# A change to a kernel

A Trainium2 kernel in Tile for eight cores. Each change is traced through the code before it is run; then its result is given, and at the end why.

## The inputs

From the reference program:

~~~python
kernel_name = 'mk_seq_preln_d2_jaxref_r4_dcb6ec'
~~~

The reference program's inputs, by name, type and shape, before any split over the cores:

~~~text
L0_attn_x: bfloat16 [16, 512, 256]
L0_attn_Wqkv: bfloat16 [256, 768]
L0_attn_Wout: bfloat16 [256, 256]
L0_ffn_Wr: bfloat16 [8, 256]
L0_ffn_br: bfloat16 [8]
L0_ffn_Wl1: bfloat16 [8, 256, 1024]
L0_ffn_bl1: bfloat16 [8, 1024]
L0_ffn_Wl2: bfloat16 [8, 512, 256]
L0_ffn_bl2: bfloat16 [8, 256]
L0_ffn_biases_N: bfloat16 [8]
L1_attn_Wq: bfloat16 [256, 256]
L1_attn_bq: bfloat16 [256]
L1_attn_Wk: bfloat16 [256, 256]
L1_attn_bk: bfloat16 [256]
L1_attn_Wv: bfloat16 [256, 256]
L1_attn_bv: bfloat16 [256]
L1_attn_Wo: bfloat16 [256, 256]
L1_attn_bo: bfloat16 [256]
L1_ffn_weight: bfloat16 [256, 256]
~~~

## The kernel

This version passes the check below. Parts that the changes do not touch are left out, as marked.

~~~python
import numpy as np
import ml_dtypes
from concourse import mybir
BF = mybir.dt.bfloat16
F32 = mybir.dt.float32
AF = mybir.ActivationFunctionType
ALU = mybir.AluOpType
AX = mybir.AxisListType
T = 512
NT = 4
D = 256
H = 16
E = 8
LIM = 60.0
LAG = 2
def input_shard_spec():
    return {"L0_attn_x": (("core_a", "core_b", "hbm"), None, None)}
def _tables():
    t = np.arange(T, dtype=np.float64)
    half = 8
# ... lines 21 to 32 left out
    ident = np.eye(128)
# ... lines 34 to 38 left out
    dup = np.kron(np.eye(4), np.block([[i16, i16], [i16, i16]]))
# ... lines 40 to 43 left out
def kernel(tc, ins, outs):
# ... lines 45 to 49 left out
    PE, DVE, ACT, POOL, SP = nc.tensor, nc.vector, nc.scalar, nc.gpsimd, nc.sync
    from contextlib import ExitStack
    with ExitStack() as st:
        cp = st.enter_context(tc.sbuf_pool(name="const", bufs=1))
        wk = st.enter_context(tc.sbuf_pool(name="work", bufs=2))
        ps_mm = st.enter_context(tc.psum_pool(name="psmm", bufs=8))
        def mmt(shape, dt=F32):
            return ps_mm.tile(shape, dt, name="mm", tag="mm")
        def rows(name, ap):
            return ap.rearrange("(k p) n -> p k n", p=128)
        xin = [cp.tile([128, NT, D], BF, name=f"xin{s}") for s in range(2)]
# ... lines 61 to 65 left out
        w1 = [cp.tile([128, 2, 1024], BF, name=f"w1_{e}") for e in range(E)]
        w2 = [cp.tile([128, 4, D], BF, name=f"w2_{e}") for e in range(E)]
# ... lines 68 to 72 left out
        bl2 = cp.tile([E, D], BF, name="bl2")
# ... lines 74 to 101 left out
        for e in range(2, E):
            SP.dma_start(out=w1[e][:], in_=ins["L0_ffn_Wl1"][e].rearrange("(k p) n -> p k n", p=128))
            SP.dma_start(out=w2[e][:], in_=ins["L0_ffn_Wl2"][e].rearrange("(k p) n -> p k n", p=128))
        ident, M12, M121, dup, ind = bt[:, 0:128], bt[:, 128:384], bt[:, 128:512], bt[:, 512:640], bt[:, 640:644]
        ind8 = bt[:, 644:652]
        M1, M2121 = bt[:, 128:256], bt[:, 256:512]
        ones16 = cp.tile([H, 1], F32, name="ones16")
        DVE.memset(ones16[:], 1.0)
        ok0 = cp.tile([8, 2], F32, name="ok0")
        ok = cp.tile([H, 2], F32, name="ok")
        flag = cp.tile([1, 1], mybir.dt.int32, name="flag")
        ones_r = cp.tile([1, 128], BF, name="ones_r")
        DVE.memset(ones_r[:], 1.0)
        nhalf = cp.tile([128, NT], F32, name="nhalf")
# ... lines 116 to 138 stand in the diff
                    DVE.bn_stats(st6[:, i], self.xs[:, tp * 2 + i])
                for i in range(2):
                    DVE.bn_aggr(self.mv[:, tp * 2 + i], st6[:, i])
# ... lines 142 to 156 stand in the diff
                tabq = tabk = ft[:, 0]
# ... lines 158 to 189 stand in the diff
                    POOL.tensor_tensor(sq[:, w], src[:, c], src[:, c], ALU.mult)
            def norms(c):
                sq = sqs.pop(c)
                p = mmt([128, 2, 4, NT])
                for w in range(2):
                    for t in range(NT):
                        PE.matmul(p[:, w, :, t], lhsT=sq[:, w, t * 128 : (t + 1) * 128], rhs=ind, start=True, stop=True)
                DVE.tensor_reduce(nmax[:, :, c * 4 : c * 4 + 4], p[:], axis=AX.X, op=ALU.max)
            def verdict():
                p = mmt([H, 2, 128], BF)
                for w in range(2):
                    PE.transpose(p[:, w], nmax[:, w], ident)
                m2 = wk.tile([H, 2], F32, name="m2")
                DVE.tensor_reduce(m2[:], p[:], axis=AX.X, op=ALU.max)
                DVE.tensor_tensor(m2[:, 0:1], m2[:, 0:1], m2[:, 1:2], ALU.mult)
                DVE.tensor_scalar(ok[:, s : s + 1], m2[:, 0:1], (LIM / scale) ** 2, None, ALU.is_le)
            def rowmax():
                rm = wk.tile([128, NT, H], F32, name="rm", bufs=1)
                for h in range(H):
                    b, c = 32 * (h % 4), h // 4
                    for t in range(NT):
                        k0 = max(0, t - 1) * 128 if local else 0
                        n = (t + 1) * 128 - k0
                        p = mmt([128, T])
                        PE.matmul(p[:, 0:n], lhsT=q32[b : b + 32, c, t * 128 : (t + 1) * 128], rhs=kd[b : b + 32, c, k0 : k0 + n], start=True, stop=True, tile_position=(b, 0))
                        sc = wk.tile([128, T], F32, name="sc", tag="xf", bufs=1)
                        DVE.tensor_copy(sc[:, 0:n], p[:, 0:n])
                        POOL.affine_select(out=sc[:, n - 128 : n], in_=sc[:, n - 128 : n], pattern=[[-1, 128]], compare_op=ALU.is_ge, fill=-3.0e38, base=0, channel_multiplier=1)
                        if local and n > 128:
                            POOL.affine_select(out=sc[:, 0:128], in_=sc[:, 0:128], pattern=[[1, 128]], compare_op=ALU.is_ge, fill=-3.0e38, base=-1, channel_multiplier=-1)
                        DVE.tensor_reduce(rm[:, t, h : h + 1], sc[:, 0:n], axis=AX.X, op=ALU.max)
                DVE.tensor_scalar_mul(rm[:], rm[:], -1.0)
                hi = wk.tile([128, NT, 4, 32], BF, name="rmh", tag="sq", bufs=2)
                mT = wk.tile([128, 2, T], BF, name="rmT", bufs=1)
                DVE.memset(hi[:], 0.0)
                rm4 = rm[:][:, :, None, :].to_broadcast([128, NT, 4, H])
                for w in range(2):
                    DVE.tensor_copy(hi[:, :, :, 0:H], rm4)
                    p = mmt([128, T], BF)
                    for t in range(NT):
                        PE.transpose(p[:, t * 128 : (t + 1) * 128], hi[:, t].rearrange("p g h -> p (g h)"), ident)
# ... lines 231 to 265 stand in the diff
            def keep_causal(v, n):
                POOL.affine_select(out=v, in_=v, pattern=[[0, 2], [0, n], [1, 128]] if n > 1 else [[0, 2], [1, 128]], compare_op=ALU.is_ge, fill=0.0, base=0, channel_multiplier=-1)
# ... lines 268 to 276 stand in the diff
                        PE.matmul(o, lhsT=kd[b : b + 32, c, kb * 128 : (kb + 1) * 128], rhs=q32[b : b + 32, c, q0:q1], start=True, stop=not exact, tile_position=(b, 0))
                        if exact:
                            h = c * 4 + hp * 2 + r
                            sel = ident[b : b + 32, b + h : b + h + 1].to_broadcast([32, 128])
                            for w in range(2):
# ... lines 282 to 289 stand in the diff
                for r in range(2):
                    ACT.activation(pt[:, r, 0:ncol], scs[r][:, 0:ncol], AF.Exp, scale=scale)
# ... lines 292 to 302 stand in the diff
                    keep_window(v[:, :, 0:3:2], 2)
                    keep_causal(v[:, :, 1:4:2], 2)
                elif ncol == 384 and eng is DVE:
                    for r in range(2):
                        w = v[:, r, 0:3:2]
                        DVE.tensor_tensor(w, w, M1[:, None, :].to_broadcast([128, 2, 128]), ALU.mult)
                elif ncol == 384:
                    keep_causal(v[:, :, 0:3:2], 2)
# ... lines 311 to 340 stand in the diff
                    t = tp * 2 + i
# ... lines 342 to 489 stand in the diff
            ACT.activation(wqk0[:, k, :, :, 0:16], src, AF.Copy)
            ACT.activation(wqk0[:, k, :, :, 16:24], src[:, :, :, 8:16], AF.Copy, scale=-1.0)
            ACT.activation(wqk0[:, k, :, :, 24:32], src[:, :, :, 0:8], AF.Copy)
        wqk0f = wqk0[:].rearrange("p k w h j -> p k w (h j)")
        xa = [cp.tile([128, NT, D], F32, name=f"xa{s}") for s in range(2)]
        wrT = cp.tile([128, 2, E], BF, name="wrT")
        brb = cp.tile([128, 16], F32, name="brb")
        bl1T = cp.tile([128, E, 8], F32, name="bl1T")
        def prep_moe():
            p = mmt([128, 2, E], BF)
            for k in range(2):
                PE.transpose(p[:, k], wr_n[:, k * 128 : (k + 1) * 128], ident[0:E, 0:E])
            DVE.tensor_copy(wrT[:], p[:])
# ... lines 503 to 530 left out
        boe = cp.tile([128, D], F32, name="boe")
        scf = cp.tile([128, 3], F32, name="scf")
        wfT = cp.tile([128, 2, D], BF, name="wfT")
        def prep_l1():
            for i in range(4):
                for k in range(2):
# ... lines 537 to 539 left out
                    if i < 2:
                        ACT.activation(wqk1[:, k, i, :, 0:16], p[:].rearrange("p (h j) -> p h j", j=16), AF.Copy)
                        src = p[:].rearrange("p (h j two) -> p h j two", h=H, two=2)
                        dst = wqk1[:, k, i, :, 16:32].rearrange("p h (j two) -> p h j two", two=2)
# ... lines 544 to 552 left out
            yield
            p = mmt([128, 8], BF)
            PE.transpose(p[:], bqk_r[:].rearrange("p h j -> p (h j)"), ident[0:8, 0:8])
            DVE.tensor_copy(bqkT[:], p[:])
            p = mmt([128, 2], BF)
            PE.transpose(p[:], bk_n[:], ident[0:2, 0:2])
            DVE.tensor_copy(bkT[:], p[:])
            yield
            p = mmt([128, D])
            for k in range(2):
                PE.matmul(p[:], lhsT=bkT[:, k : k + 1].to_broadcast([128, 128]), rhs=wvo1[:, 1, k], start=(k == 0), stop=False)
# ... lines 564 to 569 stand in the diff
            POOL.memset(onesf[:], 1.0)
            yield
            p = mmt([128, 1])
            PE.matmul(p[:], lhsT=onesf[:], rhs=wab[:], start=True, stop=True)
            DVE.tensor_scalar(scf[:, 0:1], p[:], 1.0 / 65536.0, 1e-5, ALU.mult, ALU.max)
            DVE.tensor_scalar_mul(scf[:, 1:2], scf[:, 0:1], 0.5)
            DVE.tensor_scalar_mul(scf[:, 2:3], scf[:, 0:1], -0.5)
            yield
            t1 = cp.tile([128, 2, D], BF, name="t1")
            t2 = cp.tile([128, 2, D], BF, name="t2")
            DVE.tensor_scalar(t1[:], wf_n[:], scf[:, 1:2], None, ALU.is_gt)
            DVE.tensor_scalar(t2[:], wf_n[:], scf[:, 2:3], None, ALU.is_lt)
            DVE.tensor_tensor(t1[:], t1[:], t2[:], ALU.subtract)
            yield
            for k in range(2):
                p = mmt([128, D], BF)
                for o in range(2):
                    PE.transpose(p[:, o * 128 : (o + 1) * 128], t1[:, o, k * 128 : (k + 1) * 128], ident)
                ACT.activation(wfT[:, k], p[:], AF.Copy)
            yield
        mine = [cp.tile([128, NT * D], BF, name="mine0")] + [cp.tile([128, 2 * D + 16 * h], BF, name=f"mine1{h}") for h in range(2)]
        POOL.memset(mine[2][:, 2 * D :], 0.0)
# ... lines 592 to 603 stand in the diff
                    for k in range(2):
                        PE.matmul(p[:, i], lhsT=xT[:, k, t * 128 : (t + 1) * 128], rhs=wfT[:, k], start=(k == 0), stop=(k == 1))
                dst = mine[0][:, tp * 512 : tp * 512 + 512] if s == 0 else mine[1 + tp][:, 0:512]
                DVE.scalar_tensor_tensor(dst.rearrange("p (t d) -> p t d", d=D), p[:], scf[:, 0:1], xs[:, tp * 2 : tp * 2 + 2], ALU.mult, ALU.add)
                yield "ffn"
        GROUP = [list(range(8))]
        every = [nc.dram_tensor("every0", [8, 128, NT * D], BF, kind="Internal").ap()]
        every += [cp.tile([128, 8, 2 * D + 16 * h], BF, name=f"every1{h}")[:] for h in range(2)]
        ov = outs[0].rearrange("(r s) (t p) d -> s p r t d", s=2, p=128)
        def flags():
            p = mmt([1, 1])
# ... lines 615 to 618 left out
        def send(cc, j):
            cc.remote_dma_broadcast_einops(every[j], mine[j][:], remote_sem=cc.sems[j], repeat="R p f -> S R p f" if j == 0 else "R p f -> S p R f")
# ... lines 621 to 626 left out
        def collect(cc, j):
            cc.wait_inc(cc.sems[j], 16, acquire=[every[j]])
            store(j)
        def drain(gen, n=None):
            k = 0
            for _ in gen:
                k += 1
                if n is not None and k >= n:
                    return
        def until(gen, what, cnt=1):
            for y in gen:
                if y == what:
                    cnt -= 1
                    if cnt == 0:
                        return
        def w1s(m, n=8):
            for _ in range(n):
                next(m)
        def mix(m, a, first=True):
            if first:
                w1s(m)
            done = False
            k = 0
            while not done or k < 4:
                if not done:
                    done = next(a) == "norm"
                if k < 4:
                    next(m)
# ... lines 655 to 725 stand in the diff
                collect(cc, 2)
# ... lines 727 to 735 stand in the diff
                    send(cc, j)
                for j in range(3):
                    collect(cc, j)
~~~

## The check

Each version is built for the chip and then run in the instruction-level simulator with its race detector on. The run must end, and the outputs must be finite and agree with the reference within bounds. A version can fail by a data race, a semaphore race, a deadlock, NaN or inf, wrong values, a read of memory that it has not written, or a refusal by the build. The simulator fills memory that was never written with NaN and refuses most reads of bytes that still belong to an earlier tile. Tile gives a tile its slot at its first write; tiles of one tag take their slots in the order in which the code first writes them, while other ready work may be reordered; a deadlock over slots is found when the kernel is built. The race detector takes semaphore waits and drains, with what follows from them, as order. Queue order serves between TensorE's matmuls and transposes, except in the row-tile case below; on another engine it does not order a compute instruction's write after an earlier compute instruction's read, whatever the distance. It also counts as data races, when nothing orders them, two engines on one PSUM bank and 32-partition quadrant, reads included; two matmuls from different row tiles of one tiling mode into one bank and quadrant; and two Pool instructions in which different Q7 cores both read or both write the same 16 partitions, the cores being counted from each operand's start partition. A wait on an engine's compute instruction covers its earlier compute instructions. Most reads of SBUF or PSUM bytes last written under another tensor's name are refused, padding included.

## Change 1, to the kernel above

~~~diff
--- before.py
+++ after.py
@@ -116,23 +116,28 @@
         DVE.memset(nhalf[:], -0.5)
         etile = cp.tile([128, NT], F32, name="etile")
         DVE.memset(etile[:], float(np.exp(1.0)))
+        filler = cp.tile([128, T], BF, name="filler")
+        DVE.memset(filler[:], 0.0)
+        keep_warm = [True]
+        def warm(out):
+            if keep_warm[0]:
+                PE.matmul(out, lhsT=filler[:, 0:128], rhs=filler[:, 0 : out.shape[1]], start=True, stop=True)
+        p = mmt([128, T])
+        for _ in range(10):
+            warm(p[:])
         def transp_half(src, xT, tp):
             pt = mmt([128, 2, 256], BF)
             for i in range(2):
                 for k in range(2):
-                    PE.transpose(pt[:, k, i * 128 : (i + 1) * 128], src[:, tp * 2 + i, k * 128 : (k + 1) * 128], ident)
+                    PE.transpose(pt[:, k, i * 128 : (i + 1) * 128], src[:, i, k * 128 : (k + 1) * 128], ident)
             DVE.tensor_copy(xT[:, :, tp * 256 : (tp + 1) * 256], pt[:])
-        def transp(src, name):
-            xT = wk.tile([128, 2, T], BF, name=name, bufs=1)
-            for tp in range(2):
-                transp_half(src, xT, tp)
-            return xT
         class Norm:
             def __init__(self, xs):
                 self.xs = xs
-                self.mv = wk.tile([128, NT, 2], F32, name="mv", bufs=3)
-                self.rstd = wk.tile([128, NT], F32, name="rstd", bufs=3)
-                self.xn = wk.tile([128, NT, D], BF, name="xn")
+                self.mv = wk.tile([128, NT, 2], F32, name="mv", bufs=5)
+                self.rstd = wk.tile([128, NT], F32, name="rstd", bufs=5)
+                self.xT = wk.tile([128, 2, T], BF, name="xT", bufs=3)
+                self.xn = {}
             def moments(self, tp):
                 st6 = wk.tile([128, 2, 6], F32, name="st6", bufs=4)
                 for i in range(2):
@@ -142,15 +147,20 @@
                 r = self.rstd[:, tp * 2 : tp * 2 + 2]
                 DVE.tensor_scalar_add(r, self.mv[:, tp * 2 : tp * 2 + 2, 1], 1e-5)
                 POOL.tensor_tensor(r, r, nhalf[:, 0:2], ALU.pow)
-            def scale(self, tp, o=None):
-                o = self.xn if o is None else o
-                for t in (tp * 2, tp * 2 + 1):
-                    DVE.tensor_scalar(o[:, t], self.xs[:, t], self.mv[:, t, 0:1], self.rstd[:, t : t + 1], ALU.subtract, ALU.mult)
+            def scale(self, tp):
+                self.xn[tp] = o = wk.tile([128, 2, D], BF, name="xn", bufs=5)
+                for i in range(2):
+                    t = tp * 2 + i
+                    DVE.tensor_scalar(o[:, i], self.xs[:, t], self.mv[:, t, 0:1], self.rstd[:, t : t + 1], ALU.subtract, ALU.mult)
             def transposed(self, tp):
-                if tp == 0:
-                    self.xT = wk.tile([128, 2, T], BF, name="xT", bufs=3)
-                transp_half(self.xn, self.xT, tp)
-                return self.xT
+                transp_half(self.xn[tp], self.xT, tp)
+            def steps(self, tp):
+                self.moments(tp)
+                yield "mom"
+                self.scale(tp)
+                yield "ln"
+                self.transposed(tp)
+                yield "xT"
         def attn(s, layer, xs, xo, mask_eng, exact=False):
             if layer == 0:
                 wqk, wv, wo, bias, scale, local = wqk0f, wqkv[:, :, 512:768], wout, None, 0.25, True
@@ -158,32 +168,40 @@
             else:
                 wqk, wv, wo, bias, scale, local = wqk1f, wvo1[:, 0], wvo1[:, 1], bqkT, 1.0 / 16.0, False
                 tabq, tabk = ft[:, 1], ft[:, 2]
-            ln = Norm(xs)
-            va = wk.tile([128, NT, H, 17], BF, name="va")
-            for tp in range(2):
-                ln.moments(tp)
-                yield "mom"
-                ln.scale(tp)
-                if bias is not None:
-                    for t in (tp * 2, tp * 2 + 1):
-                        POOL.tensor_tensor(xs[:, t], xs[:, t], boe[:], ALU.add)
+            ln = va = q32 = kd = on = nmax = oT = mT = None
+            guard = layer == 1 and not exact
+            def pre(tp):
+                nonlocal ln, va, q32, kd, on, nmax, oT
                 if tp == 0:
+                    ln = Norm(xs)
+                yield from ln.steps(tp)
+                if tp == 0:
+                    va = wk.tile([128, NT, H, 17], BF, name="va")
+                    q32 = wk.tile([128, 4, T], BF, name="q32")
+                    kd = wk.tile([128, 4, T], BF, name="kd")
+                    on = wk.tile([128, NT, D], BF, name="on")
+                    oT = wk.tile([128, 2, T], BF, name="oT")
+                    if guard:
+                        nmax = wk.tile([128, 2, H], BF, name="nmax")
                     POOL.memset(va[:, :, :, 16:17], 1.0)
-                yield "ln"
-                xT = ln.transposed(tp)
-                p = mmt([128, 2, D])
-                for i in range(2):
-                    t = tp * 2 + i
-                    for k in range(2):
-                        PE.matmul(p[:, i], lhsT=xT[:, k, t * 128 : (t + 1) * 128], rhs=wv[:, k], start=(k == 0), stop=(k == 1))
-                ACT.activation(va[:, tp * 2 : tp * 2 + 2, :, 0:16], p[:].rearrange("p i (h j) -> p i h j", j=16), AF.Copy)
-                yield "xT"
-            q32 = wk.tile([128, 4, T], BF, name="q32")
-            kt = wk.tile([128, 4, T], BF, name="kt", bufs=1)
-            kd = wk.tile([128, 4, T], BF, name="kd")
-            on = wk.tile([128, NT, D], BF, name="on")
-            nmax = wk.tile([128, 2, H], BF, name="nmax")
+                proj(0, tp)
+                yield "p0"
+                dupk(0, tp)
+                yield "d0"
+                vproj(tp)
+                yield "v"
+                proj(1, tp)
+                yield "p1"
+                dupk(1, tp)
+                if exact:
+                    for c in (2, 3):
+                        proj(c, tp)
+                        dupk(c, tp)
+                yield "d1"
+            def half(tp):
+                return slice(tp * 256, tp * 256 + 256)
             sqs = {}
+            kts = {}
             def squares(c):
                 sqs[c] = sq = wk.tile([128, 2, T], BF, name="sq", tag="sq", bufs=2)
                 for w, src in ((0, q32), (1, kd)):
@@ -231,35 +249,32 @@
                     DVE.tensor_copy(mT[:, w], p[:])
                     DVE.tensor_tensor(rm[:], rm[:], hi[:, :, 0, 0:H], ALU.subtract)
                 return mT
-            def proj(c, which=(0, 1)):
-                for dst, tab, w in [((kt, tabk, 1), (q32, tabq, 0))[i] for i in which]:
-                    p = mmt([128, T])
+            def proj(c, tp):
+                kts[c, tp] = wk.tile([128, 256], BF, name="kt", bufs=6)
+                for dst, tab, w in ((kts[c, tp][:], tabk, 1), (q32[:, c, half(tp)], tabq, 0)):
+                    p = mmt([128, 256])
                     for k in range(2):
-                        PE.matmul(p[:], lhsT=wqk[:, k, w, c * 128 : (c + 1) * 128], rhs=xT[:, k], start=(k == 0), stop=(k == 1))
+                        PE.matmul(p[:], lhsT=wqk[:, k, w, c * 128 : (c + 1) * 128], rhs=ln.xT[:, k, half(tp)], start=(k == 0), stop=(k == 1))
                     if bias is None:
-                        DVE.tensor_tensor(dst[:, c], p[:], tab, ALU.mult)
+                        DVE.tensor_tensor(dst, p[:], tab[:, half(tp)], ALU.mult)
                     else:
-                        DVE.scalar_tensor_tensor(dst[:, c], p[:], bias[:, w * 4 + c : w * 4 + c + 1], tab, ALU.add, ALU.mult)
-            def dupk(c):
-                p = mmt([128, T])
-                PE.matmul(p[:], lhsT=dup, rhs=kt[:, c], start=True, stop=True)
-                ACT.activation(kd[:, c], p[:], AF.Copy)
-            proj(0)
-            dupk(0)
-            yield "pre"
-            guard = layer == 1 and not exact
-            if guard:
-                squares(0)
-            if exact:
-                for c in range(1, 4):
-                    proj(c)
-                    dupk(c)
-                mT = rowmax()
+                        DVE.scalar_tensor_tensor(dst, p[:], bias[:, w * 4 + c : w * 4 + c + 1], tab[:, half(tp)], ALU.add, ALU.mult)
+            def dupk(c, tp):
+                p = mmt([128, 256])
+                PE.matmul(p[:], lhsT=dup, rhs=kts.pop((c, tp))[:], start=True, stop=True)
+                ACT.activation(kd[:, c, half(tp)], p[:], AF.Copy)
+            def vproj(tp):
+                p = mmt([128, 2, D])
+                for i in range(2):
+                    t = tp * 2 + i
+                    for k in range(2):
+                        PE.matmul(p[:, i], lhsT=ln.xT[:, k, t * 128 : (t + 1) * 128], rhs=wv[:, k], start=(k == 0), stop=(k == 1))
+                ACT.activation(va[:, tp * 2 : tp * 2 + 2, :, 0:16], p[:].rearrange("p i (h j) -> p i h j", j=16), AF.Copy)
             if local:
                 groups = [[[(0, 0, 256, 0), (1, 128, 256, 256)]], [[(1, 256, 384, 0), (2, 256, 512, 128), (3, 384, 512, 384)]]]
             else:
                 groups = [[[(0, 0, 256, 0), (1, 128, 256, 256)]], [[(0, 256, 512, 0), (1, 256, 512, 256)], [(2, 256, 512, 0), (3, 384, 512, 256)]]]
-            steps = [(half, c, hp, gi) for half in range(2) for c in range(4) for hp in range(2) for gi in range(len(groups[half]))]
+            steps = [(hf, c, hp, gi) for hf in range(2) for c in range(4) for hp in range(2) for gi in range(len(groups[hf]))]
             scq = {}
             ocs = {}
             ptiles = {}
@@ -268,9 +283,9 @@
             def keep_window(v, n):
                 POOL.affine_select(out=v, in_=v, pattern=[[0, 2], [0, n], [-1, 128]] if n > 1 else [[0, 2], [-1, 128]], compare_op=ALU.is_ge, fill=0.0, base=-1, channel_multiplier=1)
             def scores(i):
-                half, c, hp, gi = steps[i]
+                hf, c, hp, gi = steps[i]
                 scs = [mmt([128, T]) for r in range(2)]
-                for kb, q0, q1, col in groups[half][gi]:
+                for kb, q0, q1, col in groups[hf][gi]:
                     for r in range(2):
                         b = 32 * (hp * 2 + r)
                         o = scs[r][:, col : col + q1 - q0]
@@ -282,8 +297,8 @@
                                 PE.matmul(o, lhsT=sel, rhs=mT[b : b + 32, w, q0:q1], start=False, stop=w == 1, tile_position=(b, 0))
                 scq[i] = scs
             def probs(i):
-                half, c, hp, gi = steps[i]
-                g = groups[half][gi]
+                hf, c, hp, gi = steps[i]
+                g = groups[hf][gi]
                 ncol = g[-1][3] + g[-1][2] - g[-1][1]
                 scs = scq.pop(i)
                 pt = wk.tile([128, 2, T], BF, name="pt", tag="pt", bufs=9)
@@ -292,11 +307,11 @@
                 eng = DVE if mask_eng == "dve" or (mask_eng == "both" and hp == 0) or (i >= len(steps) - 2 and not exact) else POOL
                 v = pt[:].rearrange("p r (n m) -> p r n m", m=128)
                 if local and eng is DVE:
-                    m = (M121, M2121)[half]
+                    m = (M121, M2121)[hf]
                     for r in range(2):
                         DVE.tensor_tensor(pt[:, r, 0:256], pt[:, r, 0:256], m[:, 0:256], ALU.mult)
                         DVE.tensor_tensor(pt[:, r, 256:ncol], pt[:, r, 256:ncol], m[:, 0 : ncol - 256], ALU.mult)
-                elif local and half == 0:
+                elif local and hf == 0:
                     keep_causal(v[:, :, 0:3:2], 2)
                     keep_window(v[:, :, 1], 1)
                 elif local:
@@ -311,30 +326,30 @@
                 for r in range(2):
                     for kb, q0, q1, col in g:
                         for qb in range(q0 // 128, q1 // 128):
-                            ptiles[half, c, hp, r, kb, qb] = (pt[:, r], col + qb * 128 - q0)
+                            ptiles[hf, c, hp, r, kb, qb] = (pt[:, r], col + qb * 128 - q0)
             def values(i):
-                half, c, hp, gi = steps[i]
-                if (half, c) not in ocs:
-                    ocs[half, c] = mmt([128, 2, 4, 17])
-                oc = ocs[half, c]
+                hf, c, hp, gi = steps[i]
+                if (hf, c) not in ocs:
+                    ocs[hf, c] = mmt([128, T])
+                warm(ocs[hf, c][:, 136:T])
+                oc = ocs[hf, c][:, 0:136].rearrange("p (q h j) -> p q h j", q=2, h=4)
                 for r in range(2):
                     hl = hp * 2 + r
                     for q in range(2):
-                        qb = half * 2 + q
-                        kbs = [kb for kb in range(NT) if (half, c, hp, r, kb, qb) in ptiles]
+                        qb = hf * 2 + q
+                        kbs = [kb for kb in range(NT) if (hf, c, hp, r, kb, qb) in ptiles]
                         for j, kb in enumerate(kbs):
-                            ptt, col = ptiles[half, c, hp, r, kb, qb]
+                            ptt, col = ptiles[hf, c, hp, r, kb, qb]
                             PE.matmul(oc[:, q, hl], lhsT=ptt[:, col : col + 128], rhs=va[:, kb, c * 4 + hl], start=(j == 0), stop=(j == len(kbs) - 1))
                 if hp == 1:
                     rec = wk.tile([128, 2, 4], F32, name="rec")
                     DVE.reciprocal(rec[:], oc[:, :, :, 16])
                     DVE.tensor_tensor(
-                        on[:, half * 2 : half * 2 + 2, c * 64 : (c + 1) * 64].rearrange("p t (h j) -> p t h j", j=16),
+                        on[:, hf * 2 : hf * 2 + 2, c * 64 : (c + 1) * 64].rearrange("p t (h j) -> p t h j", j=16),
                         oc[:, :, :, 0:16],
                         rec[:][:, :, :, None].to_broadcast([128, 2, 4, 16]),
                         ALU.mult,
                     )
-            oT = wk.tile([128, 2, T], BF, name="oT")
             def output(tp):
                 p = mmt([128, 2, D])
                 for i in range(2):
@@ -342,148 +357,159 @@
                     for k in range(2):
                         PE.matmul(p[:, i], lhsT=oT[:, k, t * 128 : (t + 1) * 128], rhs=wo[:, k], start=(k == 0), stop=(k == 1))
                 DVE.tensor_tensor(xo[:, tp * 2 : tp * 2 + 2], p[:], xs[:, tp * 2 : tp * 2 + 2], ALU.add)
-            scores(0)
-            if not exact:
-                proj(1)
-                dupk(1)
-            yield "sc0"
-            pend = []
-            for i, (half, c, hp, gi) in enumerate(steps):
-                if i + 1 < len(steps):
-                    scores(i + 1)
-                if not exact and i in (0, 1, 2, 3):
-                    proj(2 + i // 2, [i % 2])
-                probs(i)
-                if not exact and i in (2, 4):
-                    dupk(1 + i // 2)
-                if guard and i in (4, 8, 12):
-                    squares(i // 4)
-                if guard and i in (3, 7, 11, 15):
-                    norms(i // 4)
-                if guard and i == 18:
-                    verdict()
-                while pend and pend[0] + LAG <= i:
+            def main():
+                nonlocal mT
+                if exact:
+                    mT = rowmax()
+                scores(0)
+                yield "sc0"
+                pend = []
+                for i, (hf, c, hp, gi) in enumerate(steps):
+                    if i + 1 < len(steps):
+                        scores(i + 1)
+                    if not exact and i in (0, 2, 8, 10):
+                        proj(2 + i % 8 // 2, i // 8)
+                    probs(i)
+                    if not exact and i in (1, 3, 9, 11):
+                        dupk(2 + i % 8 // 2, i // 8)
+                    if bias is not None and i in (1, 2, 9, 10):
+                        t = (i - 1) % 8 + i // 8 * 2
+                        POOL.tensor_tensor(xs[:, t], xs[:, t], boe[:], ALU.add)
+                    if guard and i in (8, 11, 14, 17):
+                        squares((i - 8) // 3)
+                    if guard and i in (11, 14, 17, 20):
+                        norms((i - 11) // 3)
+                    if guard and i == 21:
+                        verdict()
+                    while pend and pend[0] + LAG <= i:
+                        values(pend.pop(0))
+                    if gi == len(groups[hf]) - 1:
+                        pend.append(i)
+                    if i == 10:
+                        transp_half(on[:, 0:2], oT, 0)
+                    if i == 11:
+                        output(0)
+                    yield "exp"
+                while pend:
                     values(pend.pop(0))
-                if gi == len(groups[half]) - 1:
-                    pend.append(i)
-                if i == 10:
-                    transp_half(on, oT, 0)
-                if i == 11:
-                    output(0)
-                yield "exp"
-            while pend:
-                values(pend.pop(0))
-                yield "val"
-            transp_half(on, oT, 1)
-            yield "oT"
-            output(1)
-            yield "out"
-        def router(xT, xloT):
-            p = mmt([128, NT, E])
-            for t in range(NT):
+                    yield "val"
+                transp_half(on[:, 2:4], oT, 1)
+                yield "oT"
+                output(1)
+                yield "out"
+            return pre(0), pre(1), main()
+        def router(xT, xloT, tp):
+            shp = [128, 2, E]
+            p = mmt(shp)
+            for i in range(2):
                 n = 0
-                for src in (xT, xloT):
+                for src, o in ((xT, tp * 256), (xloT, 0)):
                     for k in range(2):
-                        PE.matmul(p[:, t], lhsT=src[:, k, t * 128 : (t + 1) * 128], rhs=wrT[:, k], start=(n == 0), stop=(n == 3))
+                        PE.matmul(p[:, i], lhsT=src[:, k, o + i * 128 : o + (i + 1) * 128], rhs=wrT[:, k], start=(n == 0), stop=(n == 3))
                         n += 1
-            shp = [128, NT, E]
             l = wk.tile(shp, F32, name="lg")
             lb = wk.tile(shp, F32, name="lb")
             DVE.tensor_tensor(l[:], p[:], brb[:, None, 0:8].to_broadcast(shp), ALU.add)
             DVE.tensor_tensor(lb[:], l[:], brb[:, None, 8:16].to_broadcast(shp), ALU.add)
-            m8 = wk.tile([128, NT, 8], F32, name="m8")
-            i8 = wk.tile([128, NT, 8], mybir.dt.uint32, name="i8")
-            for t in range(NT):
+            m8 = wk.tile([128, 2, 8], F32, name="m8")
+            i8 = wk.tile([128, 2, 8], mybir.dt.uint32, name="i8")
+            for t in range(2):
                 DVE.max(m8[:, t], lb[:, t])
-            for t in range(NT):
+            for t in range(2):
                 DVE.max_index(i8[:, t], m8[:, t], lb[:, t])
-            fi = wk.tile([128, NT, 2], F32, name="fi")
+            yield
+            fi = wk.tile([128, 2, 2], F32, name="fi")
             DVE.tensor_copy(fi[:], i8[:, :, 0:2])
             o1 = wk.tile(shp, F32, name="o1")
             o2 = wk.tile(shp, F32, name="o2")
             io = iota8[:, None, :].to_broadcast(shp)
             DVE.tensor_tensor(o1[:], io, fi[:, :, 0:1].to_broadcast(shp), ALU.is_equal)
             DVE.tensor_tensor(o2[:], io, fi[:, :, 1:2].to_broadcast(shp), ALU.is_equal)
-            DVE.tensor_tensor(lb[:], o2[:], o1[:], ALU.subtract)
-            DVE.tensor_tensor(l[:], l[:], lb[:], ALU.mult)
-            w = wk.tile([128, NT], F32, name="lm")
+            POOL.tensor_tensor(lb[:], o2[:], o1[:], ALU.subtract)
+            POOL.tensor_tensor(l[:], l[:], lb[:], ALU.mult)
+            yield
+            w = wk.tile([128, 2], F32, name="lm")
             DVE.reduce_sum(w[:], l[:], axis=AX.X)
-            POOL.tensor_tensor(w[:], etile[:], w[:], ALU.pow)
-            yield
-            DVE.tensor_scalar_add(w[:], w[:], 1.0)
+            POOL.tensor_tensor(w[:], etile[:, 0:2], w[:], ALU.pow)
+            POOL.tensor_scalar_add(w[:], w[:], 1.0)
+            yield
             DVE.reciprocal(w[:], w[:])
             ew = wk.tile(shp, F32, name="ew")
-            DVE.tensor_tensor(lb[:], lb[:], w[:][:, :, None].to_broadcast(shp), ALU.mult)
-            DVE.tensor_tensor(ew[:], o2[:], lb[:], ALU.subtract)
+            POOL.tensor_tensor(lb[:], lb[:], w[:][:, :, None].to_broadcast(shp), ALU.mult)
+            POOL.tensor_tensor(ew[:], o2[:], lb[:], ALU.subtract)
             ewb = wk.tile(shp, BF, name="ewb")
-            DVE.tensor_copy(ewb[:], ew[:])
+            POOL.tensor_copy(ewb[:], ew[:])
             yield ew
-            pT = mmt([E, T], BF)
-            for t in range(NT):
+            pT = mmt([E, 256], BF)
+            for t in range(2):
                 PE.transpose(pT[:, t * 128 : (t + 1) * 128], ewb[:, t], ident)
-            ewT = wk.tile([E, T], BF, name="ewT")
+            ewT = wk.tile([E, 256], BF, name="ewT")
             DVE.tensor_copy(ewT[:], pT[:])
             yield ewT
         def moe(s, xs):
-            ln = Norm(xs)
-            for tp in range(2):
-                ln.moments(tp)
-                yield "mom"
-                ln.scale(tp)
-                yield "ln"
-                xT = ln.transposed(tp)
-                yield "xT"
-            hi = ln.xn
-            ew = rt = None
-            for g in range(E // 2):
-                hs = []
-                for e in (2 * g, 2 * g + 1):
-                    h = wk.tile([128, 4, T], BF, name="h")
-                    hs.append(h)
-                    for c in range(4):
-                        ab = [mmt([128, T]) for _ in range(2)]
-                        for i in range(2):
-                            for k in range(2):
-                                PE.matmul(ab[i][:], lhsT=w1[e][:, k, i * 512 + c * 128 : i * 512 + (c + 1) * 128], rhs=xT[:, k], start=(k == 0), stop=(k == 1))
-                        sl = wk.tile([128, T], BF, name="sl", bufs=3)
-                        ACT.activation(sl[:], ab[0][:], AF.Silu, bias=bl1T[:, e, c : c + 1])
-                        DVE.scalar_tensor_tensor(h[:, c], ab[1][:], bl1T[:, e, 4 + c : 5 + c], sl[:], ALU.add, ALU.mult)
-                        if e == 0 and c == 1:
-                            xf = wk.tile([128, NT, D], F32, name="xf", bufs=1)
-                            for tp in range(2):
-                                ln.scale(tp, xf)
-                            lo = wk.tile([128, NT, D], BF, name="xlo", bufs=1)
-                            for t in range(NT):
-                                POOL.tensor_tensor(lo[:, t], xf[:, t], hi[:, t], ALU.subtract)
-                        if e == 1 and c == 0:
-                            xloT = transp(lo, "xloT")
-                        if e == 1 and c == 1:
-                            rt = router(xT, xloT)
-                            next(rt)
-                        if e == 1 and c == 3:
-                            ew = next(rt)
-                        if e == 4 and c == 0:
-                            ewT = next(rt)
-                        yield "w1"
-                if g == 2:
-                    for tp in range(2):
-                        p = mmt([128, 2, D])
-                        for i in range(2):
-                            t = tp * 2 + i
-                            PE.matmul(p[:, i], lhsT=ewT[:, t * 128 : (t + 1) * 128], rhs=bl2[:], start=True, stop=True)
-                        DVE.tensor_tensor(xs[:, tp * 2 : tp * 2 + 2], p[:], xs[:, tp * 2 : tp * 2 + 2], ALU.add)
-                es = (2 * g, 2 * g + 1)
-                for e, tp in [(e, tp) for tp in range(2) for e in es] if g == 3 else [(e, tp) for e in es for tp in range(2)]:
-                    h = hs[e % 2]
-                    p = mmt([128, 2, D])
-                    for i in range(2):
-                        t = tp * 2 + i
-                        for c in range(4):
-                            PE.matmul(p[:, i], lhsT=h[:, c, t * 128 : (t + 1) * 128], rhs=w2[e][:, c], start=(c == 0), stop=(c == 3))
-                    for i in range(2):
-                        t = tp * 2 + i
-                        DVE.scalar_tensor_tensor(xs[:, t], p[:, i], ew[:, t, e : e + 1], xs[:, t], ALU.mult, ALU.add)
-                    yield "w2"
+            ln = None
+            def pre(tp):
+                nonlocal ln
+                if tp == 0:
+                    ln = Norm(xs)
+                yield from ln.steps(tp)
+            def main():
+                for tp in range(2):
+                    hi = ln.xn[tp]
+                    rt = None
+                    for g in range(2):
+                        hs = []
+                        for e in range(4 * g, 4 * g + 4):
+                            h = wk.tile([128, 4, 256], BF, name="h", bufs=6)
+                            hs.append(h)
+                            for c in range(4):
+                                ab = mmt([128, 2, 256])
+                                for i in range(2):
+                                    for k in range(2):
+                                        PE.matmul(ab[:, i], lhsT=w1[e][:, k, i * 512 + c * 128 : i * 512 + (c + 1) * 128], rhs=ln.xT[:, k, tp * 256 : tp * 256 + 256], start=(k == 0), stop=(k == 1))
+                                sl = wk.tile([128, 256], BF, name="sl", bufs=4)
+                                ACT.activation(sl[:], ab[:, 0], AF.Silu, bias=bl1T[:, e, c : c + 1])
+                                DVE.scalar_tensor_tensor(h[:, c], ab[:, 1], bl1T[:, e, 4 + c : 5 + c], sl[:], ALU.add, ALU.mult)
+                                n = e * 4 + c
+                                if n == 0:
+                                    xf = wk.tile([128, 2, D], F32, name="xf", bufs=1)
+                                    lo = wk.tile([128, 2, D], BF, name="xlo", bufs=1)
+                                    nb = wk.tile([128, 2], F32, name="nb")
+                                    DVE.scalar_tensor_tensor(nb[:], ln.mv[:, tp * 2 : tp * 2 + 2, 0], -1.0, ln.rstd[:, tp * 2 : tp * 2 + 2], ALU.mult, ALU.mult)
+                                if n in (1, 3):
+                                    i = n // 2
+                                    t = tp * 2 + i
+                                    ACT.activation(xf[:, i], xs[:, t], AF.Identity, bias=nb[:, i : i + 1], scale=ln.rstd[:, t : t + 1])
+                                    POOL.tensor_tensor(lo[:, i], xf[:, i], hi[:, i], ALU.subtract)
+                                if n == 6:
+                                    xloT = wk.tile([128, 2, 256], BF, name="xloT", bufs=1)
+                                    transp_half(lo, xloT, 0)
+                                if n == 8:
+                                    rt = router(ln.xT, xloT, tp)
+                                    next(rt)
+                                if n in (9, 11):
+                                    next(rt)
+                                if n == 14:
+                                    ew = next(rt)
+                                if n == 20:
+                                    ewT = next(rt)
+                                yield "w1"
+                        if g == 1:
+                            p = mmt([128, 2, D])
+                            for i in range(2):
+                                PE.matmul(p[:, i], lhsT=ewT[:, i * 128 : (i + 1) * 128], rhs=bl2[:], start=True, stop=True)
+                            DVE.tensor_tensor(xs[:, tp * 2 : tp * 2 + 2], p[:], xs[:, tp * 2 : tp * 2 + 2], ALU.add)
+                        for e in range(4 * g, 4 * g + 4):
+                            h = hs[e % 4]
+                            p = mmt([128, 2, D])
+                            for i in range(2):
+                                for c in range(4):
+                                    PE.matmul(p[:, i], lhsT=h[:, c, i * 128 : (i + 1) * 128], rhs=w2[e][:, c], start=(c == 0), stop=(c == 3))
+                            for i in range(2):
+                                t = tp * 2 + i
+                                DVE.scalar_tensor_tensor(xs[:, t], p[:, i], ew[:, i, e : e + 1], xs[:, t], ALU.mult, ALU.add)
+                            yield "w2"
+            return pre(0), pre(1), main()
         wqk0 = cp.tile([128, 2, 2, H, 32], BF, name="wqk0")
         for k in range(2):
             src = wqkv[:, k, 0:512].rearrange("p (w h j) -> p w h j", w=2, j=16)
@@ -564,6 +590,7 @@
             PE.matmul(p[:], lhsT=ones_r[:], rhs=bo_r[:], start=False, stop=True)
             DVE.tensor_copy(boe[:], p[:])
             yield
+        def prep_ffn():
             wab = cp.tile([128, 1], F32, name="wab")
             DVE.tensor_reduce(wab[:], wf_n[:].rearrange("p k n -> p (k n)"), axis=AX.X, op=ALU.add, apply_absolute_value=True)
             onesf = cp.tile([128, 128], F32, name="onesf")
@@ -592,12 +619,8 @@
         def ffn(s, xs):
             ln = Norm(xs)
             for tp in range(2):
-                ln.moments(tp)
-                yield "mom"
-                ln.scale(tp)
-                yield "ln"
-                xT = ln.transposed(tp)
-                yield "xT"
+                yield from ln.steps(tp)
+                xT = ln.xT
                 p = mmt([128, 2, D])
                 for i in range(2):
                     t = tp * 2 + i
@@ -655,71 +678,66 @@
                     k += 1
         ENGINES = {mybir.EngineType.Activation, mybir.EngineType.PE, mybir.EngineType.DVE, mybir.EngineType.Pool}
         with tc.manual_schedule(engines=ENGINES):
-            a0 = attn(0, 0, xin[0], xa[0], "both")
-            b0 = attn(1, 0, xin[1], xa[1], "both")
-            a1 = attn(0, 1, xa[0], xa[0], "pool")
-            b1 = attn(1, 1, xa[1], xa[1], "both")
-            ma, mb = moe(0, xa[0]), moe(1, xa[1])
+            a0p, a0q, a0 = attn(0, 0, xin[0], xa[0], "both")
+            b0p, b0q, b0 = attn(1, 0, xin[1], xa[1], "both")
+            a1p, a1q, a1 = attn(0, 1, xa[0], xa[0], "pool")
+            b1p, b1q, b1 = attn(1, 1, xa[1], xa[1], "both")
+            map_, maq, ma = moe(0, xa[0])
+            mbp, mbq, mb = moe(1, xa[1])
             fa, fb = ffn(0, xa[0]), ffn(1, xa[1])
-            pl1 = prep_l1()
+            pl1, pf = prep_l1(), prep_ffn()
             def run(*gens):
                 for g in gens:
                     next(g)
-            def w1p(n=8):
+            def side(m, n, *gens):
+                gens = list(gens)
                 for _ in range(n):
-                    next(ma)
-                    next(pl1, None)
-            until(a0, "sc0")
-            run(b0, b0)
+                    next(m)
+                    if gens:
+                        g = gens.pop(0)
+                        if g is not None:
+                            next(g, None)
+                assert not gens
+            run(a0p, a0p, a0q, a0p, a0q, a0p, a0p, a0q, a0)
+            run(a0p, b0p, a0p, b0p, a0p)
             prep_moe()
-            run(a0)
+            run(a0, a0q, a0, a0q, a0, a0q, a0, a0q, a0)
             bound0()
-            run(a0, a0, a0, a0, a0, a0, a0)
-            run(a0, a0, a0, a0)
-            until(b0, "sc0")
-            run(a0, ma, a0, ma, a0, b0, ma, a0)
-            run(b0, a0, b0, a0, b0, a0, b0, a0, b0, ma, b0, ma, b0, b0, ma)
-            w1s(ma)
-            run(ma, b0, ma, b0, ma, b0, ma, b0)
-            w1p()
-            run(ma, b0, mb, ma, b0, mb, ma, b0, mb, ma, b0)
-            w1p(1)
-            run(b0)
-            w1p(1)
-            run(b0)
-            w1p(1)
-            run(b0)
-            w1p(2)
-            run(mb)
-            w1p(1)
-            run(mb)
-            w1p(2)
-            run(mb, ma, ma, ma, ma)
-            w1p()
+            run(a0q, a0, b0p, a0, b0q, a0, b0q, a0, b0p, a0, b0q, a0, b0p, a0, b0p, map_, a0, b0p, map_, a0, b0p, map_, a0)
+            run(a0, b0)
+            run(b0, a0, b0, a0, b0, a0, b0, a0, b0, maq)
+            keep_warm[0] = False
+            side(ma, 16, None, None, maq, None, None, maq, None, None, b0q, None, b0q, None, b0q, None, b0q)
+            run(ma, b0, b0q, ma, b0, ma, b0, ma, b0, b0)
+            side(ma, 16, None, pl1, pl1, pl1, pl1, pl1, pl1, pl1, pl1)
+            run(ma, b0, ma, b0, ma, b0, mbp, ma, b0, mbp, b0, b0)
+            side(ma, 16, mbp, b0, pl1, b0, pl1, b0, pl1, b0, None, mbq, pl1, mbq, pl1, mbq, pl1, a1p)
             drain(pl1)
-            run(ma, ma, a1, mb, ma, a1, mb, ma, mb, a1, a1, mb, a1, mb, a1, mb)
-            drain(ma)
-            until(a1, "sc0")
-            run(mb, mb)
-            run(a1, mb, a1, mb, a1, a1, mb, a1, a1, mb)
-            for _ in range(2):
-                w1s(mb)
-                run(a1, mb, a1, mb, a1, a1, mb, a1, a1, mb)
-            w1s(mb)
-            run(mb, a1, mb, a1, b1, mb, a1, b1, mb, b1, a1, b1, a1, b1, a1, b1)
-            drain(mb)
-            until(b1, "sc0")
-            run(b1, a1, b1, a1, b1, a1, b1, fa, b1, fa, fa, b1, fa, b1, fa, fa, b1, fa, fa)
+            run(ma, a1p, ma, a1p, ma, a1p, ma)
+            side(ma, 16, None, a1p, None, None, a1p, None, a1p, None, a1p, None, a1)
+            run(ma, a1, ma, a1, ma, a1, a1, ma, a1)
+            side(mb, 16, a1q, None, a1q, None, a1q, None, a1q, None, a1q, None, a1q, None, a1q, None, a1q)
+            run(a1, mb, a1, mb, a1, a1, mb, a1, mb)
+            side(mb, 16, None, pf, None, pf, None, pf, None, pf)
+            drain(pf)
+            run(a1, mb, a1, mb, a1, a1, mb, a1, mb, a1)
+            side(mb, 16, b1p, None, b1p, None, None, b1p, None, b1p, None, b1p, None, b1p, None, b1p, None, b1p)
+            run(a1, mb, a1, mb, a1, a1, mb, a1, a1, mb, a1)
+            side(mb, 16)
+            run(a1, mb, b1, mb, a1, b1, mb, a1, b1, mb, a1, b1)
+            keep_warm[0] = True
+            run(b1q, b1, b1q, b1, fa, b1q, b1, fa, b1q, b1, fa, b1q, b1q, fa, b1q, fa, b1q, b1, fa, b1, fa, fa)
         with tc.collective(replica_groups=GROUP, shared_outs=every, sems=3) as cc:
             with tc.manual_schedule(engines=ENGINES):
                 send(cc, 0)
-                run(b1, b1, b1, b1, b1, fb, b1, fb, b1, fb, b1, fb)
+                run(b1, b1, b1, b1, fb, b1, fb, b1, fb, b1, fb)
                 collect(cc, 0)
                 send(cc, 1)
                 run(b1, b1, b1, b1)
+                collect(cc, 1)
+                run(b1, b1)
                 flags()
-                collect(cc, 1)
-                run(b1, b1, b1)
+                run(b1)
                 drain(b1)
                 drain(fb)
                 send(cc, 2)
@@ -727,9 +745,9 @@
         DVE.tensor_reduce(flag[:], every[2][0:1, :, 2 * D], axis=AX.X, op=ALU.max)
         with tc.If(nc.values_load(flag[0:1, 0:1], min_val=0, max_val=1) > 0):
             for s in range(2):
-                drain(attn(s, 0, xin[s], xa[s], "pool", exact=True))
-                drain(moe(s, xa[s]))
-                drain(attn(s, 1, xa[s], xa[s], "pool", exact=True))
+                for gens in (attn(s, 0, xin[s], xa[s], "pool", exact=True), moe(s, xa[s]), attn(s, 1, xa[s], xa[s], "pool", exact=True)):
+                    for g in gens:
+                        drain(g)
                 drain(ffn(s, xa[s]))
             with tc.collective(replica_groups=GROUP, shared_outs=every, sems=3) as cc:
                 for j in range(3):
~~~

### Trace

1. Hunks in order.
- H1: new `filler`, `warm`, one `mm` tile with ten warm matmuls; `transp_half` indexes `src[:, i]`; `transp` removed; `Norm` gets `xT` (bufs 3), `xn` per half (bufs 5), `mv`/`rstd` bufs 5.
- H2: `attn` splits into `pre(0)`, `pre(1)`, `main`; `boe` add moves to `main`; `kt` becomes `[128, 256]`, bufs 6.
- H3: `proj`, `dupk`, `vproj` work per half; `half` renamed `hf`.
- H4: `ocs` becomes `[128, T]` with `warm` in columns 136:512.
- H5: `main` reorders projections, squares, norms, verdict.
- H6: `router` and `moe` run per half; `ab` is one bank; `xf` on ACT; some router arithmetic on POOL; `h` bufs 6.
- H7: `prep_ffn` split out; `ffn` uses `ln.steps`.
- H8: new interleaving; `collect(cc, 1)` and `flags` moved.

2. Does `warm` destroy an accumulation? It writes `ocs[hf, c][:, 136:T]`, 376 columns, with `start=True`. By the Trainium skill's PSUM page this clears written bits over the whole bank and touched quadrants, but not data. It is issued before the r/q loop in `values`. Each `oc[:, q, hl]` group there runs from `j == 0` to its last `kb` before the next begins. At hp=1 the hp=0 groups are finished and only read, so lost bits cost nothing. Columns 0:136 equal 2*4*17. DVE reads only those, after the hp=1 matmuls. `filler` is memset before use, and its operands are BF in SBUF. The first warm tile is never read.

3. Is every byte in the halves produced first? In layer 0, step 4 is c=2; `scores(4)` comes at i=3, while `proj(2, 0)` is at i=0 and `dupk(2, 0)` at i=1. Step 6 is scored at i=5, after `dupk(3, 0)` at i=3. For half 1, `scores(12)` falls at i=11, after `dupk(2, 1)` at i=9; `scores(14)` at i=13 follows `dupk(3, 1)` at i=11. Layer 1 has 24 steps, c=2 of half 1 being step 16, later still. The expression `2 + i % 8 // 2` gives 2, 3, 2, 3. Squares at 8, 11, 14, 17 give c=0..3; norms at 11, 14, 17, 20 pop them in turn, at most two `sq` live. Verdict at 21 follows all four.

4. Does the moved `boe` add alter the norm input? i=1,2,9,10 give t=0,1,2,3. `pre(0)` has scaled rows 0,1 before `main`. Rows 2,3 need `pre(1)` past "ln" before i=9; step 6 checks it. `output(0)` at 11 and the final `output(1)` come after their adds.

5. Does any `next` overrun? Yields: each attention `pre` 8; layer 0 `main` 1+16+2+1+1=21; layer 1 `main` 1+24+1+1+1=28; `moe.pre` 3; `moe.main` 64+16=80; `ffn` 8. Schedule for a0: 1+5+10+1+4=21. b0: 1+5+5+6+4=21. ma and mb: four times 16+4=80. a1: 1+5+5+6+7+4=28. The `a0p`, `a0q`, `b0p`, `b0q`, `a1p`, `a1q`, `b1p`, `b1q` calls each total 8. fa is called 8 times. The longest `side` lists hold 16 entries for n=16, so `assert not gens` holds.

6. Do those calls meet the data dependences?
- `scores(8)` of a0 is its ninth call, after `a0q` reaches 8. b0 reaches i=7 after its eighth `b0q`. a1 reaches i=7 after all eight `a1q`. b1's i=7 is its ninth call, after the last `b1q`.
- `map_` starts after a0's thirteenth call, i=11, which issues `output(0)`. `maq` starts after a0's "out". `mbp` follows b0 i=12; `mbq` follows b0's "out".
- `a1p` starts after ma's tp=0 part, whose 40 yields are spent; `a1q` starts after ma's 80. `b1p` starts after mb's first 40, `b1q` after all 80.
- fb starts after 14 b1 calls, one past `output(0)`.
- Before `flags()` b1 has 4+6+7+4+2=23 calls, i=21 included, so `ok[:, 1:2]` is written. a1's verdict is earlier.

7. Router timing: `next(rt)` at n=8, 9, 11, 14, 20 meets yields 1 to 5; the fourth is `ew`, the fifth `ewT`. `ew` precedes the first "w2"; `ewT` precedes the `bl2` matmul at g=1. `lo` is filled at n=1 and n=3, transposed at n=6, used at n=8. `nb` is -mean*rstd, so ACT Identity gives (x-mean)*rstd in fp32; last-bit differences are far below the BF split. POOL operands here are all SBUF.

8. `ab` is 2*256*4 = 2048 bytes, one bank. Could ACT read `ab[:, 0]` while PE writes `ab[:, 1]`, or DVE read beside ACT? Tile serializes same-bank access by two engines within a tensor, and DVE needs `sl`, which ACT writes after its read. The second group's start cannot harm the first, already complete.

9. Slots. `xT`, three: mb takes a0's, a1 takes b0's after `proj(3, 1)` at i=10, b1 takes ma's after 80 yields; fa and fb reuse mb's and a1's. `xn`, five: the sixth, maq's, reuses a0p's; later ones reuse tiles whose readers precede them. maq's stays held to ma tp=1 n=3, before b1p. `va`, `q32`, `kd`, `on`, `oT`: a1 after a0 is finished, b1 after b0. `h`: four per group; a third new one in the next group waits on a "w2" already earlier in PE order. `pt`: about four to five for the late a1 plus three for b1, within nine.

10. PSUM deadlock: two attentions at rest hold 2+1 each, six. `scores(i + 1)` makes eight. A `proj` tile then waits for `scs` of step i, which ACT frees through `probs(i)`; its PE inputs are already issued, and its `pt` slots are freed by earlier `values`. No cycle.

11. Space: `h` +4096, `xn` +1024, `filler` +1024; `kt`, `sl`, `xf`, `xlo`, `xloT` and router tiles shrink by more. There is no net growth.

12. Collectives: send 1 precedes `collect(cc, 1)` on every core, and nothing sent depends on that collect's store, so the move makes no cycle. Whether a left-out line still calls `transp` is not shown.

13. The fallback drains `pre(0)`, `pre(1)`, `main` in order; exact `pre` also builds c=2,3 for both halves before `rowmax`, and `nonlocal mT` carries its result.

14. No fault has been found. The riskiest new access is the `start=True` warm write into the live `oc` bank, closed by its place before any open group in `values`. The PSUM slot pressure is next, closed by ACT's independent release. The forecast is a pass.

Verdict before the run: it passes the check (chance of passing: 82 in 100).

### Result

The version passed the check.

## Why change 1 passed

A near version deadlocked:

~~~text
concourse.bass_interp.DeadlockException: Deadlock detected!
Tile kt_593 (needed by I-601, InstTensorTensor from kernel.py::258) is waiting for a slot of tag 'kt' (without tag= or offset=, a tile's tag is its name) of pool 'work' (bufs=1); all of that tag's slots are held by kt_255.
Tile mm_661 (needed by I-662, InstMatmult from kernel.py::124) is waiting for a slot of tag 'mm' (without tag= or offset=, a tile's tag is its name) of pool 'psmm' (bufs=8); all of that tag's slots are held by mm_583, mm_598, mm_602, mm_632, mm_638, mm_639, mm_646, mm_650.
If the tiles on a line above must be live at the same time, raise bufs= for their tag or give some of them another tag.
[cut]
~~~

From that version to this one (the hunks that bear on the fault; one other is left out):

~~~diff
--- before.py
+++ after.py
@@ -179,5 +179,4 @@
                     va = wk.tile([128, NT, H, 17], BF, name="va")
                     q32 = wk.tile([128, 4, T], BF, name="q32")
-                    kt = wk.tile([128, 4, T], BF, name="kt", bufs=1)
                     kd = wk.tile([128, 4, T], BF, name="kd")
                     on = wk.tile([128, NT, D], BF, name="on")
@@ -203,4 +202,5 @@
                 return slice(tp * 256, tp * 256 + 256)
             sqs = {}
+            kts = {}
             def squares(c):
                 sqs[c] = sq = wk.tile([128, 2, T], BF, name="sq", tag="sq", bufs=2)
@@ -251,15 +251,16 @@
                 return mT
             def proj(c, tp):
-                for dst, tab, w in ((kt, tabk, 1), (q32, tabq, 0)):
+                kts[c, tp] = wk.tile([128, 256], BF, name="kt", bufs=6)
+                for dst, tab, w in ((kts[c, tp][:], tabk, 1), (q32[:, c, half(tp)], tabq, 0)):
                     p = mmt([128, 256])
                     for k in range(2):
                         PE.matmul(p[:], lhsT=wqk[:, k, w, c * 128 : (c + 1) * 128], rhs=ln.xT[:, k, half(tp)], start=(k == 0), stop=(k == 1))
                     if bias is None:
-                        DVE.tensor_tensor(dst[:, c, half(tp)], p[:], tab[:, half(tp)], ALU.mult)
+                        DVE.tensor_tensor(dst, p[:], tab[:, half(tp)], ALU.mult)
                     else:
-                        DVE.scalar_tensor_tensor(dst[:, c, half(tp)], p[:], bias[:, w * 4 + c : w * 4 + c + 1], tab[:, half(tp)], ALU.add, ALU.mult)
+                        DVE.scalar_tensor_tensor(dst, p[:], bias[:, w * 4 + c : w * 4 + c + 1], tab[:, half(tp)], ALU.add, ALU.mult)
             def dupk(c, tp):
                 p = mmt([128, 256])
-                PE.matmul(p[:], lhsT=dup, rhs=kt[:, c, half(tp)], start=True, stop=True)
+                PE.matmul(p[:], lhsT=dup, rhs=kts.pop((c, tp))[:], start=True, stop=True)
                 ACT.activation(kd[:, c, half(tp)], p[:], AF.Copy)
             def vproj(tp):
~~~

The place that could most easily have broken is the `kt` buffer, now that projections of several attentions interleave.

In the near version one `kt = wk.tile([128, 4, T], BF, name="kt", bufs=1)` served a whole attention, from the first `proj(0, tp)` in `pre(0)` to `dupk(3, 1)` at `i == 11` of `main`. The schedule issues b0's fourth `b0p` call, its first `proj`, after a0's `i == 8` and before its `i == 10`.

The message says `kt_593`, needed by I-601, an InstTensorTensor, waits for the slot held by `kt_255`. Line 258 is the `bias is None` write of `proj`, which only a0 and b0 issue before the fallback, and a0's `kt` comes first, so `kt_255` is a0's and `kt_593` b0's. The DVE write I-601 then stands ahead of a0's `proj(3, 1)` writes under `manual_schedule`. `kt_255` cannot be released until those writes and `dupk(3, 1)` are done, so the order closes a cycle. The full `mm` tag is likely the jam behind it.

The passing version allocates `kts[c, tp] = wk.tile([128, 256], BF, name="kt", bufs=6)` and `dupk` ends its use with `kts.pop((c, tp))`. Each `pre(0)`, `pre(1)` and `main` has at most one such tile between `proj` and `dupk`, so two overlapping attentions need at most six. The deciding rule, one slot per live tile of a tag, is the message's.

On a chip. No chip run of this version is shown, and a pass in the simulator leaves that open.

The trace in hindsight. The recounted yields, calls and bytes stand. But the real risk went untested: step 9 walks `xT`, `xn`, `va`, `h` and `pt` and leaves out `kt`, and step 10 looks for a slot cycle only in PSUM. `kt` appears as a listing in step 1 and a size in step 11. Steps 3, 5 and 6 supply the call counts from which the `kt` lifetimes follow, yet that conclusion was not drawn. Step 14 names the `warm` write as riskiest, while the near run points to `kt`. The `pt` figure in step 9 ("about four to five") and the release argument in step 10 were estimates; the pass settles that neither tag deadlocks under this schedule. Step 12 left open whether a left-out line calls `transp`; the version built and ran.

To carry over. When generators of several attentions are interleaved under a fixed engine order, list every tag's live tiles from first write to last use, the small scratch tags included, and check that, where all of a tag's slots are held, no new first write stands ahead, directly or through another engine, of work that a holder still needs.
